# A change to a kernel

A Trainium2 kernel in raw Bass. Each change is traced through the code before it is run; then its result is given, and at the end why.

## The inputs

The reference program's inputs, by name, type and shape:

~~~text
x: float32 [64, 64, 128]
ctx_512: float32 [64, 64, 64]
itok_BxS2xS_0_7: int32 [64, 64, 64]
L0_xattn_Wq: float32 [128, 1024]
L0_xattn_Wk: float32 [64, 1024]
L0_xattn_Wv: float32 [64, 1024]
L0_xattn_Wo: float32 [1024, 128]
L0_xattn_bo: float32 [128]
L0_ffn_Wg: float32 [8, 128]
L0_ffn_routing_bias: float32 [8]
L0_ffn_W1: float32 [8, 341, 128]
L0_ffn_W2: float32 [8, 341, 128]
L0_ffn_W3: float32 [8, 128, 341]
L0_ffn_Ws1: float32 [341, 128]
L0_ffn_Ws2: float32 [341, 128]
L0_ffn_Ws3: float32 [128, 341]
L1_xattn_proj_in: float32 [8, 256, 128]
L1_xattn_proj_out: float32 [8, 128, 256]
L1_ffn_w_gate: float32 [512, 128]
L1_ffn_w_up: float32 [512, 128]
L1_ffn_w_down: float32 [128, 512]
~~~

## The kernel

This version passes the check below. Parts that the changes do not touch are left out, as marked.

~~~python
import concourse.bass as bass
from concourse import mybir
from contextlib import ExitStack
fp32 = mybir.dt.float32
f32r = mybir.dt.float32r
bf16 = mybir.dt.bfloat16
int32 = mybir.dt.int32
ALU = mybir.AluOpType
ACT = mybir.ActivationFunctionType
AX = mybir.AxisListType
B, S, D = 64, 64, 128
DC = 64
TOK = B * S
P = 128
TILES = TOK // P
CT = 4
CHUNKS = TILES // CT
CW = CT * P
BPT = P // S
HEADS, HD = 16, 64
HP = HEADS // 2
# ... lines 22 to 28 stand in the diff
ROUND = 1.5 * 2.0 ** 23
class Self:
    def __init__(self, eng, sem):
        self.eng, self.sem, self.n = eng, sem, 0
    def done(self, ins):
        ins.then_inc(self.sem, 1)
        self.n += 1
    def wait(self):
        self.eng.wait_ge(self.sem, self.n)
    def clear(self):
        self.wait()
        self.eng.sem_clear(self.sem)
        self.n = 0
class Ring:
    def __init__(self, banks, full, free, mid=None):
        self.banks, self.full, self.free, self.mid = banks, full, free, mid
    def bank(self, k):
        return self.banks[k % len(self.banks)]
    def wait_free(self, eng, n):
        eng.wait_ge(self.free, n + 1)
    def wait_full(self, eng, n):
        eng.wait_ge(self.full, n + 1)
    def wait_mid(self, eng, n):
        eng.wait_ge(self.mid, n + 1)
    def wait_read(self, eng, n):
        eng.wait_ge(self.free, n + 1 + len(self.banks))
def raw(ap):
    return ap.bitcast(fp32)
def kernel_program(nc, x, ctx_in, itok, Wq, Wk, Wv, Wo, bo, Wg, rbias, W1, W2, W3, Ws1, Ws2, Ws3,
                   p_in, p_out, w_gate, w_up, w_down, out, phases=4):
    top = ExitStack()
    with top:
        def sb(stack, name, shape, dt=fp32):
            return stack.enter_context(nc.sbuf_tensor(name, shape, dt))
        def sem(stack, name):
            return stack.enter_context(nc.semaphore(name))
        X = sb(top, "X", [P, TILES, D])
# ... lines 66 to 76 stand in the diff
        def residual(dve, me, bs, ag, got, c, free):
            part = X[:, bass.ds(c * CT, CT), :]
            me.done(dve.tensor_tensor(part, got[:, :].rearrange("p (t d) -> p t d", t=CT), part, ALU.add))
# ... lines 80 to 111 left out
        with p1:
            GH, GL = (sb(p1, n, [P, HP, P], f32r) for n in ("GH", "GL"))
            VH, VL = (sb(p1, n, [P, HP, P], f32r) for n in ("VH", "VL"))
# ... lines 115 to 117 left out
            sel = sb(p1, "sel", [2 * HEADS, HP, 2, S], bf16)
            bs, ag = sb(p1, "bs", [P, CT, 6]), sb(p1, "ag", [P, CT, 2])
            p0 = ExitStack()
            with p0:
# ... lines 122 to 129 left out
                s_mm, s_hi, s_lo, s_me, s_pool = (sem(p0, n) for n in ("s0_mm", "s0_hi", "s0_lo", "s0_me", "s0_pool"))
                wkT_bank, wvT_bank = (bank[i][:, :].rearrange("p (h c) -> p h c", h=HP) for i in (2, 3))
                with nc.Block() as block:
                    @block.sync
                    def _(sp):
                        sp.dma_start(wq[:, :, :], Wq.rearrange("i (h c) -> i h c", h=HP)).then_inc(s_w, 16)
                        sp.dma_start(wk[:, :, :], Wk.rearrange("i (h c) -> i h c", h=HP)).then_inc(s_w, 16)
                        for q in range(4):
                            n = TILES // 4
                            sp.dma_start(X[:, q * n:(q + 1) * n, :], x_t[:, q * n:(q + 1) * n, :]).then_inc(s_x[q // 2], 16)
# ... lines 140 to 231 left out
            with ExitStack() as st1:
                XH, XL = (sb(st1, n, [P, CW], f32r) for n in ("XH", "XL"))
# ... lines 234 to 316 left out
                with nc.Block() as block:
                    @block.sync
                    def _(sp):
# ... lines 320 to 328 left out
                        for j in range(CT):
                            load_v(0, j)
# ... lines 331 to 342 stand in the diff
                            for j in range(CT):
                                sp.wait_ge(O.full, pv_item(c - 1, j) + 3)
# ... lines 345 to 351 left out
                    def _(pe):
                        def do(stage, j, base, k, c, needs=None):
# ... lines 354 to 394 left out
                            elif stage == "scoresT":
# ... lines 396 to 398 left out
                                for i in range(2):
                                    T.wait_free(pe, n + i)
                                    to = T.bank(k + i)[:, :].rearrange("p (h q) -> p h q", h=4)
# ... lines 402 to 571 left out
        def turn_weights(name, st, s_in, loads, items):
            K = Ring(bank[0:6], sem(st, name + "_full"), sem(st, name + "_free"), sem(st, name + "_high"))
            with nc.Block() as block:
                @block.sync
                def _(sp):
                    sp.wait_ge(s_in, 16 * loads)
                @block.tensor
                def _(pe):
# ... lines 580 to 586 left out
                def _(act):
                    for n, (parts, rows, cols, hi, lo) in enumerate(items):
                        K.wait_full(act, n)
                        act.copy(hi, K.bank(n)[0:rows, 0:cols]).then_inc(K.mid, 1)
                @block.vector
                def _(dve):
                    dve.sem_inc(K.free, len(K.banks))
# ... lines 594 to 736 stand in the diff
                            ins.then_inc(R.full, 1)
                        elif stage == "normT":
                            pe.wait_ge(s_xn, c + 1)
                            R.wait_free(pe, v)
                            for j in range(CT):
# ... lines 742 to 750 stand in the diff
                    act_dev(act)
# ... lines 752 to 880 stand in the diff
                            ins = pe.matmul(R.bank(0)[:, j * 2 * ER:(j + 1) * 2 * ER], x_[:, j * P:(j + 1) * P], self.wgT[:, :],
                                            start=(m == 0), stop=(m == 1))
                    ins.then_inc(R.full, 1)
                elif stage == "weightsT":
# ... lines 885 to 891 stand in the diff
                    act.wait_ge(self.s_sub, c + 1)
                    act.activation(self.ex[:, :, :], self.ex[:, :, :], ACT.Exp).then_inc(self.s_exp, 1)
            def on_vector(self, dve, me, stage, R, n, c):
                if stage == "weights":
                    self.rank(dve, me, R, n)
                elif stage == "exp":
# ... lines 898 to 906 stand in the diff
                got = R.bank(0)[:, 0:CT * 2 * ER].rearrange("p (t h e) -> p t h e", t=CT, h=2)
                R.wait_full(dve, n)
# ... lines 909 to 930 left out
            def weigh(self, dve, me, c):
                ex = self.ex
                dve.wait_ge(self.s_exp, c + 1)
                me.done(dve.scalar_tensor_tensor(self.w0[:, :, :], self.w0[:, :, :], float(TOPK), ex[:, :, :], ALU.is_lt, ALU.mult))
                me.wait()
                me.done(dve.tensor_reduce(self.total[:, :], self.w0[:, :, :], AX.X, ALU.add))
# ... lines 937 to 948 stand in the diff
                self.chl = sb(st, "chl", [P, CHUNKS, CW], f32r)
                self.masked = sb(st, "masked", [P, 2, CW], f32r)
                ones = sb(st, "ones3f", [P, P])
# ... lines 952 to 956 left out
                with nc.Block() as block:
                    @block.sync
                    def _(sp):
                        for part, done in ((slice(0, nb), self.s_first), (slice(nb, TILES * BPT), self.s_rest)):
                            for h in (0, S):
                                sp.dma_start(self.cn[h:h + S, part, :], ck[:, part, :]).then_inc(done, 16)
                                sp.dma_start(self.names[h:h + S, part, :], ik[:, part, :]).then_inc(done, 16)
                    @block.gpsimd
                    def _(pool):
                        pool.memset(ones[:, :], 1.0).then_inc(self.s_one, 1)
                    @block.vector
                    def _(dve):
                        dve.wait_ge(self.s_one, 1)
                        dve.tensor_copy(self.ones[:, :], ones[:, :]).then_inc(self.s_one, 1)
                        dve.wait_ge(self.s_one, 2)
            def of(self, c, h=0):
                nb = CT * BPT
# ... lines 974 to 983 stand in the diff
                if stage == "names":
                    self.here(act, c)
                    act.copy(self.chl[:, c, :], self.of(c)).then_inc(self.s_copied, 1)
# ... lines 987 to 992 left out
            def mask(self, dve, e, c, WBK):
# ... lines 994 to 1000 left out
                dve.scalar_tensor_tensor(self.masked[:, e % 2, :], names, float(e), raw(self.chl[:, c, :]),
                                         ALU.is_equal, ALU.mult).then_inc(self.s_mask, 1)
        pin_n = sb(top, "pin_n", [P, E1 * D1 // P, D])
        pout_n = sb(top, "pout_n", [D, E1, D1])
        q_n = [sb(top, "wgate_n", [P, I1 // P, D]), sb(top, "wup_n", [P, I1 // P, D]), sb(top, "wdown_n", [D, I1])]
# ... lines 1006 to 1024 stand in the diff
                        sp.dma_start(pin_n[:, :, :], p_in.rearrange("e (h p) i -> p (e h) i", p=P)).then_inc(s_w1, 16)
                        sp.dma_start(pout_n[:, :, :], p_out.rearrange("e i d -> i e d")).then_inc(s_w1, 16)
                        sp.dma_start(q_n[0][:, :, :], w_gate.rearrange("(k p) i -> p k i", p=P)).then_inc(s_w1, 16)
                        sp.dma_start(q_n[1][:, :, :], w_up.rearrange("(k p) i -> p k i", p=P)).then_inc(s_w1, 16)
                        sp.dma_start(q_n[2][:, :], w_down).then_inc(s_w1, 16)
# ... lines 1030 to 1045 stand in the diff
                POH, POL = (sb(st3, n, [P, E1 * D1 // P, D], f32r) for n in ("POH", "POL"))
                items = []
                for u in range(0, E1 * D1 // P, 4):
                    items.append(([(i * P, P, pin_n[:, u + i, :]) for i in range(4)], D, 4 * P,
                                  PIH[:, u * P:(u + 4) * P], PIL[:, u * P:(u + 4) * P]))
                    flat = lambda w: w[:, u:u + 4, :].rearrange("p u d -> p (u d)")
                    items.append(([(i * D, D, pout_n[:, (u + i) // 2, (u + i) % 2 * P:((u + i) % 2 + 1) * P]) for i in range(4)],
                                  P, 4 * D, flat(POH), flat(POL)))
# ... lines 1054 to 1061 stand in the diff
                WQ = [sb(st4, n, [P, 4, P if n == "WQd" else P], bf16) for n in ("WQg", "WQu", "WQd")]
                ones = sb(st4, "ones4", [P, P])
# ... lines 1064 to 1066 left out
                s_one, s_abs, s_sum, s_wi, s_wtb, s_wq, s_me = (
# ... lines 1068 to 1070 left out
                with nc.Block() as block:
                    @block.gpsimd
                    def _(pool):
                        pool.memset(ones[:, :], 1.0).then_inc(s_one, 1)
                    @block.tensor
                    def _(pe):
# ... lines 1077 to 1086 left out
                    def _(act):
# ... lines 1088 to 1093 left out
                    def _(dve):
# ... lines 1095 to 1124 left out
                T = Ring(bank[4:6], sem(st4, "turn_full"), sem(st4, "turn_free"))
# ... lines 1126 to 1291 left out
                    def _(sp):
                        for q in range(4):
                            n = TILES // 4
                            sp.dma_start(out_t[:, q * n:(q + 1) * n, :], X[:, q * n:(q + 1) * n, :]).then_inc(s_out, 16)
                        sp.wait_ge(s_out, 64)
# ... lines 1297 to 1312 left out
~~~

## The check

Each version is built for the chip and then run in the instruction-level simulator with its race detector on. The run must end, and the outputs must be finite and agree with the reference within bounds. A version can fail by a data race, a semaphore race, a deadlock, NaN or inf, wrong values, a read of memory that it has not written, or a refusal by the build. The simulator fills memory that was never written with NaN and refuses most reads of bytes that still belong to an earlier tile.

## Change 1, to the kernel above

~~~diff
--- before.py
+++ after.py
@@ -22,7 +22,14 @@
 E0, H0 = 9, D * 2 * 4 // 3
 ER = E0 - 1
 TOPK = 4
-HK = [(k, min(P, H0 - k)) for k in range(0, H0, P)]
+MAIN = H0 // P
+REST = H0 - MAIN * P
+RU = -(-E0 * REST // P)
+NU0 = E0 * MAIN + RU
+REST_LAST = E0 * REST - (RU - 1) * P
+REST_PIECES = [[(e, max(0, m * P - e * REST), min(REST, (m + 1) * P - e * REST) - max(0, m * P - e * REST),
+                 max(0, e * REST - m * P)) for e in range(E0) if e * REST < (m + 1) * P and (e + 1) * REST > m * P]
+               for m in range(RU)]
 E1, D1 = 8, 256
 I1 = 512
 EPS = 1e-5
@@ -66,11 +73,11 @@
         MV = sb(top, "MV", [P, TILES, 2])
         ident = sb(top, "ident", [P, P])
         identb = sb(top, "identb", [P, P], bf16)
-        w1n, w2n = (sb(top, n, [P, E0, len(HK), D]) for n in ("w1n", "w2n"))
-        w3n = sb(top, "w3n", [D, E0, H0])
+        w1n, w2n = (sb(top, n, [P, NU0, D]) for n in ("w1n", "w2n"))
+        w3n = sb(top, "w3n", [D, NU0 * P])
         wgn, rb_bc = sb(top, "wgn", [ER, D]), sb(top, "rb_bc", [P, ER])
         s_w0 = sem(top, "s_w0")
-        W0_LOADS = 2 * len(HK) * 2 + 4
+        W0_LOADS = 2 * (4 + sum(len(pieces) for pieces in REST_PIECES)) + 6
         bank = [top.enter_context(nc.psum_tensor(f"bank{i}", [P, 512], fp32)) for i in range(8)]
         x_t = x.rearrange("b s d -> (b s) d").rearrange("(t p) d -> p t d", p=P)
         out_t = out.rearrange("b s d -> (b s) d").rearrange("(t p) d -> p t d", p=P)
@@ -331,12 +338,24 @@
                         sp.wait_ge(R.full, 4)
                         load_t(1)
                         for to, shared, routed in ((w1n, Ws1, W1), (w2n, Ws2, W2)):
-                            for k, (h, n) in enumerate(HK):
-                                sp.dma_start(to[0:n, 0, k, :], shared[h:h + n, :]).then_inc(s_w0, 16)
-                                sp.dma_start(to[0:n, 1:E0, k, :],
-                                             routed[:, h:h + n, :].rearrange("e h d -> h e d")).then_inc(s_w0, 16)
-                        sp.dma_start(w3n[:, 0, :], Ws3).then_inc(s_w0, 16)
-                        sp.dma_start(w3n[:, 1:E0, :], W3.rearrange("e d h -> d e h")).then_inc(s_w0, 16)
+                            for k in range(MAIN):
+                                h = slice(k * P, (k + 1) * P)
+                                sp.dma_start(to[:, k, :], shared[h, :]).then_inc(s_w0, 16)
+                                sp.dma_start(to[:, MAIN:E0 * MAIN, :].rearrange("p (e k) d -> p e k d", k=MAIN)[:, :, k, :],
+                                             routed[:, h, :].rearrange("e h d -> h e d")).then_inc(s_w0, 16)
+                            for m, pieces in enumerate(REST_PIECES):
+                                for e, first, n, at in pieces:
+                                    h = slice(MAIN * P + first, MAIN * P + first + n)
+                                    sp.dma_start(to[at:at + n, E0 * MAIN + m, :],
+                                                 routed[e - 1, h, :] if e else shared[h, :]).then_inc(s_w0, 16)
+                        main, rest = slice(0, MAIN * P), slice(MAIN * P, H0)
+                        r0 = E0 * MAIN * P
+                        sp.dma_start(w3n[:, main], Ws3[:, main]).then_inc(s_w0, 16)
+                        sp.dma_start(w3n[:, r0:r0 + REST], Ws3[:, rest]).then_inc(s_w0, 16)
+                        sp.dma_start(w3n[:, MAIN * P:r0].rearrange("d (e h) -> d e h", e=ER),
+                                     W3[:, :, main].rearrange("e d h -> d e h")).then_inc(s_w0, 16)
+                        sp.dma_start(w3n[:, r0 + REST:r0 + E0 * REST].rearrange("d (e h) -> d e h", e=ER),
+                                     W3[:, :, rest].rearrange("e d h -> d e h")).then_inc(s_w0, 16)
                         sp.dma_start(wgn[:, :], Wg).then_inc(s_w0, 16)
                         sp.dma_start(rb_bc[:, :], rbias.rearrange("(a e) -> a e", a=1).to_broadcast([P, ER])).then_inc(s_w0, 16)
                         def refill(c):
@@ -594,143 +613,125 @@
                     for n, (parts, rows, cols, hi, lo) in enumerate(items):
                         K.wait_mid(dve, n)
                         dve.tensor_tensor(lo, K.bank(n)[0:rows, 0:cols], raw(hi), ALU.subtract).then_inc(K.free, 1)
-        def make_selector(st, name, n):
-            f, r = sb(st, name + "f", [n, n, P]), sb(st, name, [n, n, P], f32r)
-            s = sem(st, name + "_made")
-            with nc.Block() as block:
-                @block.gpsimd
-                def _(pool):
-                    pool.memset(f[:, :, :], 0.0).then_inc(s, 1)
-                    pool.wait_ge(s, 1)
-                    pool.affine_select(out=f[:, :, :], in_=f[:, :, :], compare_op=ALU.not_equal, fill=1.0, base=0,
-                                       pattern=[[-1, n], [0, P]], channel_multiplier=1).then_inc(s, 1)
-                @block.vector
-                def _(dve):
-                    dve.wait_ge(s, 2)
-                    dve.tensor_copy(r[:, :, :], f[:, :, :]).then_inc(s, 1)
-                    dve.wait_ge(s, 3)
-            return r
-        def experts_phase(tag, st, nexp, nparts, up, down, rows, first_w, gates):
+        HALF = 64
+        def experts_phase(tag, st, NU, up, down, rows, weighted, gates):
             glu = len(up(0)) == 2
-            NU, NW = nexp * nparts, nexp - first_w
-            XH, XL = (sb(st, n + tag, [P, CW], f32r) for n in ("XH", "XL"))
+            NS = max(w for w in weighted if w is not None) + 1
+            NG = sum(w is not None for w in weighted)
+            user = [[u for u in range(NU) if weighted[u] == s] for s in range(NS)]
+            HD = 3 if glu else 4
+            LAG, TURN = (3, 1) if glu else (4, 2)
+            NORM, NORMT = (8, 12) if glu else (6, 9)
+            assert NU % HD == 0 and NU % 4 == 0 and NS % 2 == 0 and CHUNKS % 2 == 0
+            XH, XL = ([sb(st, f"{n}{tag}{q}", [P, CW], f32r) for q in range(2)] for n in ("XH", "XL"))
             xn, stt = sb(st, "xn" + tag, [P, CT, D]), sb(st, "stt" + tag, [P, CT, 2])
             bs, ag = sb(st, "bs" + tag, [P, CT, 6]), sb(st, "ag" + tag, [P, CT, 2])
             act1 = sb(st, "act1" + tag, [P, 2, CW]) if glu else None
-            prod = sb(st, "prod" + tag, [P, 2, CW]) if glu else None
-            HD = 3 if glu else 4
-            assert NU % HD == 0
+            hid = sb(st, "hid" + tag, [P, HD, CW])
             HH, HL = (sb(st, n + tag, [P, HD, CW], f32r) for n in ("HH", "HL"))
             WB = sb(st, "WB" + tag, [P, 2, CW])
-            tmp, acc = sb(st, "tmp" + tag, [P, 2, CW]), sb(st, "acc" + tag, [P, CW])
+            acc = sb(st, "acc" + tag, [P, CW])
             dve_dev, act_dev = finish_deviation(st, tag)
-            U1 = Ring(bank[0:2] if glu else bank[0:4], sem(st, "u1_full" + tag), sem(st, "u1_free" + tag), sem(st, "u1_high" + tag))
+            U1 = Ring(bank[0:2] if glu else bank[0:4], sem(st, "u1_full" + tag), sem(st, "u1_free" + tag))
             U2 = Ring(bank[2:4], sem(st, "u2_full" + tag), sem(st, "u2_free" + tag))
             EO = Ring(bank[4:6], None, sem(st, "eo_free" + tag))
             R = Ring(bank[6:7], sem(st, "r_full" + tag), sem(st, "r_free" + tag), sem(st, "r_high" + tag))
             WBK = Ring(bank[7:8], sem(st, "wb_full" + tag), sem(st, "wb_free" + tag))
-            s_me, s_pool, s_xn, s_hi, s_lo, s_down, s_acc = (
-                sem(st, n + tag) for n in ("me", "pool", "x_normal", "h_high", "h_low", "down_done", "acc_added"))
-            LAG = 3
-            WEIGH = nparts + LAG
-            NORM = max(NU - 8, NU // 2)
-            def again(v, n, odd):
-                return n if odd and v == 0 else n - 1
+            s_me, s_xn, s_gated, s_hi, s_lo, s_down = (
+                sem(st, n + tag) for n in ("me", "x_normal", "hidden_weighted", "h_high", "h_low", "down_done"))
+            RI = gates.items
+            def r_item(c, i):
+                return RI * c + RI - 2 + i
+            def x_item(c):
+                return 0 if isinstance(c, int) and c == 0 else r_item(c - 1, 1)
             def wait_count(eng, sem_, value):
                 if not (isinstance(value, int) and value <= 0):
                     eng.wait_ge(sem_, value)
-            RI = gates.items
-            def r_item(c, i):
-                return RI * c + i
-            def x_item(c):
-                return 0 if isinstance(c, int) and c == 0 else r_item(c, -1)
-            def place_free(eng, v, n):
-                wait_count(eng, s_down, n + 1 - HD)
-            def order(c, first, last, do):
-                for v in range(NU + LAG + 1):
-                    if v < NU:
-                        do("up", v, c)
-                    if v == 1 and not first:
-                        do("back", r_item(c, 0), c - 1)
-                    for stage, step, i, ahead in gates.stages:
-                        if v == step and not (ahead and last):
-                            do(stage, r_item(c, i), c + 1 if ahead else c)
-                    if v == NORM and not last:
-                        do("norm", 0, c + 1)
-                    if v == NU and not last:
-                        do("normT", r_item(c, RI - 1), c + 1)
-                    if 0 <= v - 1 < NU:
-                        do("hidden", v - 1, c)
-                    if 0 <= v - LAG < NU:
-                        do("down", v - LAG, c)
-                    e, k = divmod(v, nparts)
-                    if k == 0 and gates.masks and e < nexp:
-                        do("mask", e, c)
-                    e, k = divmod(v - nparts, nparts)
-                    if k == 0 and first_w <= e < nexp:
-                        do("spread", e, c)
-                    e, k = divmod(v - WEIGH, nparts)
-                    if k == 0 and 0 <= e < nexp:
-                        do("weigh", e, c)
+            def gated(c, u):
+                return c * NG + sum(w is not None for w in weighted[:u + 1])
+            def order(c, q, first, last, do):
+                def past(stage, u):
+                    if u >= 0:
+                        do(stage, u, c, q)
+                    elif not first:
+                        do(stage, NU + u, c - 1, 1 - q)
+                for v in range(NU):
+                    do("up", v, c, q)
+                    for s in range(NS):
+                        if gates.masks and user[s][0] - 2 == v:
+                            do("mask", s, c, q)
+                        if gates.masks and user[s][0] - 2 == v - NU and not last:
+                            do("mask", s, c + 1, 1 - q)
+                        if user[s][0] - 1 == v:
+                            do("spread", s, c, q)
+                        if user[s][0] - 1 == v - NU and not last:
+                            do("spread", s, c + 1, 1 - q)
+                    past("hidden", v - TURN)
+                    past("down", v - LAG)
+                    if v == LAG and not first:
+                        do("collect", 0, c - 1, 1 - q)
+                    if v == LAG + 2 and not first:
+                        do("back", r_item(c, 0), c - 1, 1 - q)
+                    if not last:
+                        if v == NORM:
+                            do("norm", 0, c + 1, 1 - q)
+                        if v == NORMT:
+                            do("normT", r_item(c, 1), c + 1, 1 - q)
+                        for stage, step, i in gates.stages:
+                            if v == step:
+                                do(stage, r_item(c, i), c + 1, 1 - q)
             def run(eng, do, clear=lambda: None):
-                for stage in gates.ahead:
-                    do(stage, 0, 0)
-                do("norm", 0, 0)
-                do("normT", 0, 0)
-                order(0, True, False, do)
+                do("norm", 0, 0, 0)
+                do("normT", 0, 0, 0)
+                for stage, item in gates.first:
+                    do(stage, item, 0, 0)
+                if gates.masks:
+                    do("mask", 0, 0, 0)
+                    if user[0][0] == 0:
+                        do("spread", 0, 0, 0)
+                order(0, 0, True, False, do)
                 clear()
-                with eng.Fori(1, CHUNKS - 1) as c:
-                    order(c, False, False, do)
+                with eng.Fori(0, CHUNKS // 2 - 1) as i:
+                    order(i * 2 + 1, 1, False, False, do)
+                    order(i * 2 + 2, 0, False, False, do)
                     clear()
-                order(CHUNKS - 1, False, True, do)
-                do("back", r_item(CHUNKS - 1, RI - 1), CHUNKS - 1)
-            def on_pool(v):
-                return glu and v % 3 == 1
-            def low_part(eng, v, n):
-                place_free(eng, v, n)
-                eng.wait_ge(s_hi, n + 1)
-                wait_count(eng, s_lo, n)
-                m = rows(v)
-                eng.tensor_tensor(HL[0:m, v % HD, :], prod[0:m, v % 2, :], raw(HH[0:m, v % HD, :]),
-                                  ALU.subtract).then_inc(s_lo, 1)
+                order(CHUNKS - 1, 1, False, True, do)
+                for v in range(LAG):
+                    if NU - TURN + v < NU:
+                        do("hidden", NU - TURN + v, CHUNKS - 1, 1)
+                    do("down", NU - LAG + v, CHUNKS - 1, 1)
+                do("collect", 0, CHUNKS - 1, 1)
+                do("back", r_item(CHUNKS - 1, 1), CHUNKS - 1, 1)
             with nc.Block() as block:
                 @block.tensor
                 def _(pe):
-                    def do(stage, v, c):
+                    def do(stage, v, c, q):
+                        n = c * NU + v
                         if stage == "up":
-                            n = c * NU + v
                             if v == 0:
                                 R.wait_read(pe, x_item(c))
                             for i, (hi, lo) in enumerate(up(v)):
                                 U = (U1, U2)[i]
-                                wait_count(pe, U.free, again(v, n, NU % 2) + 2 if glu else n + 1)
+                                U.wait_free(pe, n)
                                 for m, (w, x_) in enumerate(((hi, XH), (lo, XH), (hi, XL))):
-                                    ins = pe.matmul(U.bank(v)[0:rows(v), :], w, x_[:, :], start=(m == 0), stop=(m == 2))
+                                    ins = pe.matmul(U.bank(v)[0:rows(v), :], w, x_[q][:, :], start=(m == 0), stop=(m == 2))
                                 ins.then_inc(U.full, 1)
                         elif stage == "down":
-                            n = c * NU + v
-                            e, k = divmod(v, nparts)
-                            if glu:
-                                pe.wait_ge(s_lo, n + 1)
-                            else:
-                                U1.wait_read(pe, n)
-                            if k == 0:
-                                wait_count(pe, EO.free, again(e, c * nexp + e, nexp % 2) + 2)
+                            pe.wait_ge(s_lo, n + 1)
+                            if v == 0:
+                                EO.wait_free(pe, c)
                             hi, lo = down(v)
                             for m, (w, h) in enumerate(((hi, HH), (lo, HH), (hi, HL))):
-                                ins = pe.matmul(EO.bank(e)[:, :], w, h[0:rows(v), v % HD, :],
-                                                start=(k == 0 and m == 0), stop=(k == nparts - 1 and m == 2))
+                                ins = pe.matmul(EO.bank(q)[:, :], w, h[0:rows(v), v % HD, :],
+                                                start=(v == 0 and m == 0), stop=(v == NU - 1 and m == 2))
                             ins.then_inc(s_down, 1)
                         elif stage == "spread":
-                            n = c * NW + v - first_w
-                            gates.ready(pe, R, v, n, r_item(c, gates.turned))
-                            WBK.wait_free(pe, n)
-                            pairs = gates.products(v - first_w)
-                            for m, (w, x_) in enumerate(pairs):
-                                ins = pe.matmul(WBK.bank(0)[:, :], w, x_, start=(m == 0), stop=(m == len(pairs) - 1))
-                            ins.then_inc(WBK.full, 1)
+                            gates.ready(pe, R, v, c)
+                            WBK.wait_free(pe, c * NS + v)
+                            w, x_ = gates.product(v)
+                            pe.matmul(WBK.bank(0)[:, :], w, x_, start=True, stop=True).then_inc(WBK.full, 1)
                         elif stage == "back":
-                            pe.wait_ge(s_acc, (c + 1) * (nexp - 1))
+                            EO.wait_read(pe, c)
                             R.wait_free(pe, v)
                             for j in range(CT):
                                 ins = pe.transpose(R.bank(0)[:, j * P:(j + 1) * P], acc[:, j * P:(j + 1) * P], ident[:, :])
@@ -742,9 +743,7 @@
                                 ins = pe.transpose(R.bank(0)[:, j * P:(j + 1) * P], xn[:, j, :], ident[:, :])
                             ins.then_inc(R.full, 1)
                         else:
-                            if stage == "weights":
-                                R.wait_read(pe, x_item(c))
-                            gates.on_tensor(pe, stage, R, v, c, XH, XL)
+                            gates.on_tensor(pe, stage, R, v, c, XH[q], XL[q])
                     run(pe, do)
                 @block.scalar
                 def _(act):
@@ -752,129 +751,152 @@
                     if glu:
                         act.sem_inc(U1.free, 2)
                     act.sem_inc(WBK.free, 1)
-                    def do(stage, v, c):
+                    act.sem_inc(EO.free, 2)
+                    def do(stage, v, c, q):
                         n = c * NU + v
                         if stage == "up":
                             m = rows(v)
-                            U1.wait_full(act, n)
                             if glu:
-                                wait_count(act, U2.free, again(v, n, NU % 2) + 2)
+                                U2.wait_free(act, n)
+                                U1.wait_full(act, n)
                                 act.activation(act1[0:m, v % 2, :], U1.bank(v)[0:m, :], ACT.Silu).then_inc(U1.free, 1)
                             else:
-                                place_free(act, v, n)
-                                act.activation(HH[0:m, v % HD, :], U1.bank(v)[0:m, :], ACT.Relu).then_inc(U1.mid, 1)
-                        elif stage == "hidden" and glu:
+                                wait_count(act, s_lo, n + 1 - HD)
+                                U1.wait_full(act, n)
+                                act.activation(hid[0:m, v % HD, :], U1.bank(v)[0:m, :], ACT.Relu).then_inc(U1.free, 1)
+                        elif stage == "hidden":
                             m = rows(v)
-                            U2.wait_read(act, n)
-                            place_free(act, v, n)
-                            act.copy(HH[0:m, v % HD, :], prod[0:m, v % 2, :]).then_inc(s_hi, 1)
+                            wait_count(act, s_down, n + 1 - HD)
+                            if weighted[v] is None:
+                                U2.wait_read(act, n)
+                            else:
+                                act.wait_ge(s_gated, gated(c, v))
+                            act.copy(HH[0:m, v % HD, :], hid[0:m, v % HD, :]).then_inc(s_hi, 1)
                         elif stage == "spread":
-                            n = c * NW + v - first_w
-                            WBK.wait_full(act, n)
-                            EO_done = c * nexp + v - 1
-                            wait_count(act, EO.free, EO_done + 2)
-                            act.copy(WB[:, (v - first_w) % 2, :], WBK.bank(0)[:, :]).then_inc(WBK.free, 1)
+                            if v >= 2:
+                                act.wait_ge(s_gated, gated(c, user[v - 2][-1]))
+                            elif not (isinstance(c, int) and c == 0):
+                                act.wait_ge(s_gated, gated(c - 1, user[NS + v - 2][-1]))
+                            WBK.wait_full(act, c * NS + v)
+                            act.copy(WB[:, v % 2, :], WBK.bank(0)[:, :]).then_inc(WBK.free, 1)
+                        elif stage == "collect":
+                            if not (isinstance(c, int) and c == 0):
+                                R.wait_full(act, r_item(c, 0))
+                            act.wait_ge(s_down, (c + 1) * NU)
+                            act.copy(acc[:, :], EO.bank(q)[:, :]).then_inc(EO.free, 1)
                         elif stage == "normT":
                             R.wait_full(act, v)
-                            act.copy(XH[:, :], R.bank(0)[:, :]).then_inc(R.mid, 1)
+                            act.copy(XH[q][:, :], R.bank(0)[:, :]).then_inc(R.mid, 1)
                         else:
                             gates.on_scalar(act, stage, c)
                     run(act, do)
                 @block.gpsimd
                 def _(pool):
-                    def do(stage, v, c):
-                        e = v
-                        if stage == "weigh" and e > 0:
-                            EO.wait_read(pool, c * nexp + e)
-                            wait_count(pool, s_acc, c * (nexp - 1) + e - 1)
-                            pool.tensor_tensor(acc[:, :], acc[:, :], tmp[:, e % 2, :], ALU.add).then_inc(s_acc, 1)
-                        elif stage == "hidden" and on_pool(v):
-                            low_part(pool, v, c * NU + v)
+                    def do(stage, v, c, q):
+                        if stage == "up" and weighted[v] is not None:
+                            m, s = rows(v), weighted[v]
+                            (U2 if glu else U1).wait_read(pool, c * NU + v)
+                            WBK.wait_read(pool, c * NS + s)
+                            pool.tensor_tensor(hid[0:m, v % HD, :], hid[0:m, v % HD, :], WB[0:m, s % 2, :],
+                                               ALU.mult).then_inc(s_gated, 1)
                     run(pool, do)
                 @block.vector
                 def _(dve):
                     me = Self(dve, s_me)
                     dve.sem_inc(R.free, 1)
-                    dve.sem_inc(EO.free, 2)
                     dve.sem_inc(U2.free if glu else U1.free, 2 if glu else 4)
                     dve_dev(dve, me)
-                    r_low = [0]
-                    def do(stage, v, c):
+                    def do(stage, v, c, q):
                         n = c * NU + v
-                        if stage == "up":
+                        if stage == "up" and glu:
                             m = rows(v)
-                            if glu:
-                                U1.wait_read(dve, n)
-                                U2.wait_full(dve, n)
-                                wait_count(dve, s_hi, again(v, n, NU % 2))
-                                wait_count(dve, s_lo, again(v, n, NU % 2))
-                                dve.tensor_tensor(prod[0:m, v % 2, :], U2.bank(v)[0:m, :], act1[0:m, v % 2, :],
-                                                  ALU.mult).then_inc(U2.free, 1)
-                            else:
-                                place_free(dve, v, n)
-                                U1.wait_mid(dve, n)
-                                dve.scalar_tensor_tensor(HL[0:m, v % HD, :], U1.bank(v)[0:m, :], 0.0,
-                                                         raw(HH[0:m, v % HD, :]), ALU.max,
-                                                         ALU.subtract).then_inc(U1.free, 1)
-                        elif stage == "hidden" and glu and not on_pool(v):
-                            low_part(dve, v, n)
-                        elif stage == "weigh":
-                            if v > 0:
-                                wait_count(dve, s_acc, c * (nexp - 1) + max(v - 2, 0))
-                            if v >= first_w:
-                                WBK.wait_read(dve, c * NW + v - first_w)
-                            dve.wait_ge(s_down, c * NU + (v + 1) * nparts)
-                            to = tmp[:, v % 2, :] if v else acc[:, :]
-                            if v < first_w:
-                                ins = dve.tensor_copy(to, EO.bank(v)[:, :])
-                            else:
-                                ins = dve.tensor_tensor(to, EO.bank(v)[:, :], WB[:, (v - first_w) % 2, :], ALU.mult)
-                            ins.then_inc(EO.free, 1)
+                            wait_count(dve, s_lo, n + 1 - HD)
+                            U1.wait_read(dve, n)
+                            U2.wait_full(dve, n)
+                            dve.tensor_tensor(hid[0:m, v % HD, :], U2.bank(v)[0:m, :], act1[0:m, v % 2, :],
+                                              ALU.mult).then_inc(U2.free, 1)
+                        elif stage == "hidden":
+                            m = rows(v)
+                            wait_count(dve, s_down, n + 1 - HD)
+                            dve.wait_ge(s_hi, n + 1)
+                            dve.tensor_tensor(HL[0:m, v % HD, :], hid[0:m, v % HD, :], raw(HH[0:m, v % HD, :]),
+                                              ALU.subtract).then_inc(s_lo, 1)
                         elif stage == "norm":
                             normalise(dve, me, stt, xn, c, s_xn)
                         elif stage == "normT":
-                            R.wait_mid(dve, x_number(c))
-                            dve.tensor_tensor(XL[:, :], R.bank(0)[:, :], raw(XH[:, :]), ALU.subtract).then_inc(R.free, 1)
+                            R.wait_mid(dve, c)
+                            dve.tensor_tensor(XL[q][:, :], R.bank(0)[:, :], raw(XH[q][:, :]), ALU.subtract).then_inc(R.free, 1)
                         elif stage == "back":
                             R.wait_full(dve, v)
                             residual(dve, me, bs, ag, R.bank(0), c, R.free)
                         elif stage == "mask":
                             gates.mask(dve, v, c, WBK)
+                        elif stage in ("up", "spread", "down", "collect"):
+                            pass
                         else:
                             gates.on_vector(dve, me, stage, R, v, c)
                     run(dve, do, me.clear)
                     me.wait()
-        def x_number(c):
-            return c
         class Router:
-            items, turned, masks, ahead = 4, 2, False, ()
-            stages = (("weights", 1, 1, False), ("exp", 2, 0, False), ("weightsT", 5, 2, False))
+            items, masks, first = 4, False, (("weights", 1), ("exp", 0), ("weightsT", 2))
+            stages = (("weights", 13, 2), ("exp", 14, 0), ("weightsT", NU0 - 1, 3))
             def __init__(self, st, wgT):
                 self.wgT = wgT
-                self.sel = make_selector(st, "sel_e", ER)
-                self.wtok = sb(st, "wtok", [P, CT, ER])
-                self.WTH, self.WTL = (sb(st, n, [ER, CW], f32r) for n in ("WTH", "WTL"))
+                self.wtok = sb(st, "wtok", [P, CT, 2, HALF])
+                self.WT = sb(st, "WT", [2 * HALF, CW], f32r)
+                self.sel = sb(st, "sel_e", [2 * HALF, ER + RU, P], f32r)
                 self.s_wtok = sem(st, "w_ready")
                 self.lg, self.ex, self.w0 = (sb(st, n, [P, CT, ER]) for n in ("logits", "exps", "w_raw"))
                 self.mx, self.total = sb(st, "mx", [P, CT]), sb(st, "w_total", [P, CT])
                 self.gt, self.eq = (sb(st, n, [P, CT, ER, ER]) for n in ("gt", "eq"))
                 self.lower = sb(st, "lower", [P, ER, ER])
                 self.s_sub, self.s_exp, self.s_tri = (sem(st, n) for n in ("s_sub", "s_exp", "s_tri"))
-                with nc.Block() as block:
-                    @block.gpsimd
-                    def _(pool):
-                        pool.memset(self.lower[:, :, :], 1.0).then_inc(self.s_tri, 1)
-                        pool.wait_ge(self.s_tri, 1)
-                        pool.affine_select(out=self.lower[:, :, :], in_=self.lower[:, :, :], compare_op=ALU.is_gt,
-                                           fill=0.0, base=0, pattern=[[1, ER], [-1, ER]],
-                                           channel_multiplier=0).then_inc(self.s_tri, 1)
-            def ready(self, pe, R, e, n, turned):
-                if e == E0 - ER:
-                    R.wait_read(pe, turned)
-            def products(self, e):
-                return [(self.sel[:, e, :], self.WTH[:, :]), (self.sel[:, e, :], self.WTL[:, :])]
+                tmp = ExitStack()
+                with tmp:
+                    f, g = sb(tmp, "sel_f", [2 * HALF, ER + RU, P]), sb(tmp, "sel_g", [2 * HALF, RU, P])
+                    s_p, s_f = sem(tmp, "sel_pool"), sem(tmp, "sel_made")
+                    with nc.Block() as block:
+                        @block.gpsimd
+                        def _(pool):
+                            me = Self(pool, s_p)
+                            pool.memset(self.lower[:, :, :], 1.0).then_inc(self.s_tri, 1)
+                            pool.wait_ge(self.s_tri, 1)
+                            pool.affine_select(out=self.lower[:, :, :], in_=self.lower[:, :, :], compare_op=ALU.is_gt,
+                                               fill=0.0, base=0, pattern=[[1, ER], [-1, ER]],
+                                               channel_multiplier=0).then_inc(self.s_tri, 1)
+                            me.done(pool.memset(self.wtok[:, :, :, :], 0.0))
+                            me.wait()
+                            me.done(pool.memset(self.wtok[:, :, :, 0:1], 1.0))
+                            me.done(pool.memset(f[:, 0:ER, :], 0.0))
+                            me.done(pool.memset(f[:, ER:ER + RU, :], 1.0))
+                            me.done(pool.memset(g[:, :, :], 1.0))
+                            me.wait()
+                            for base in (0, HALF):
+                                me.done(pool.affine_select(out=f[:, 0:ER, :], in_=f[:, 0:ER, :], compare_op=ALU.not_equal,
+                                                           fill=1.0, base=-1 - base, pattern=[[-1, ER], [0, P]],
+                                                           channel_multiplier=1))
+                                me.wait()
+                            for to, base in ((f[:, ER:ER + RU, :], 0), (g[:, :, :], HALF * REST)):
+                                me.done(pool.affine_select(out=to, in_=to, compare_op=ALU.is_ge, fill=0.0, base=base,
+                                                           pattern=[[P, RU], [1, P]], channel_multiplier=-REST))
+                                me.wait()
+                                me.done(pool.affine_select(out=to, in_=to, compare_op=ALU.is_ge, fill=0.0, base=REST - 1 - base,
+                                                           pattern=[[-P, RU], [-1, P]], channel_multiplier=REST))
+                                me.wait()
+                            pool.tensor_tensor(f[:, ER:ER + RU, :], f[:, ER:ER + RU, :], g[:, :, :], ALU.add).then_inc(s_f, 1)
+                        @block.vector
+                        def _(dve):
+                            dve.wait_ge(s_f, 1)
+                            dve.tensor_copy(self.sel[:, :, :], f[:, :, :]).then_inc(s_f, 1)
+                            dve.wait_ge(s_f, 2)
+            def ready(self, pe, R, s, c):
+                if s == 0:
+                    R.wait_read(pe, 2 if isinstance(c, int) and c == 0 else 4 * c + 1)
+            def product(self, s):
+                return self.sel[:, s, :], self.WT[:, :]
             def on_tensor(self, pe, stage, R, n, c, XH, XL):
                 if stage == "weights":
+                    R.wait_read(pe, n - 1)
                     R.wait_free(pe, n)
                     for j in range(CT):
                         for m, x_ in enumerate((XH, XL)):
@@ -885,7 +907,8 @@
                     pe.wait_ge(self.s_wtok, c + 1)
                     R.wait_free(pe, n)
                     for j in range(CT):
-                        ins = pe.transpose(R.bank(0)[0:ER, j * P:(j + 1) * P], self.wtok[:, j, :], ident[:, :])
+                        ins = pe.transpose(R.bank(0)[0:2 * HALF, j * P:(j + 1) * P],
+                                           self.wtok[:, j, :, :].rearrange("p a e -> p (a e)"), ident[:, :])
                     ins.then_inc(R.full, 1)
             def on_scalar(self, act, stage, c):
                 if stage == "exp":
@@ -898,9 +921,10 @@
                     self.weigh(dve, me, c)
                 elif stage == "weightsT":
                     R.wait_full(dve, n)
-                    me.done(dve.tensor_copy(self.WTH[:, :], R.bank(0)[0:ER, :]))
+                    me.done(dve.tensor_copy(self.WT[:, :], R.bank(0)[0:2 * HALF, :]))
                     me.wait()
-                    dve.tensor_tensor(self.WTL[:, :], R.bank(0)[0:ER, :], raw(self.WTH[:, :]), ALU.subtract).then_inc(R.free, 1)
+                    lower = self.WT[HALF:2 * HALF, :]
+                    dve.tensor_tensor(lower, R.bank(0)[HALF:2 * HALF, :], raw(lower), ALU.subtract).then_inc(R.free, 1)
             def rank(self, dve, me, R, n):
                 lg, ex = self.lg, self.ex
                 wide = [P, CT, ER, ER]
@@ -937,12 +961,15 @@
                 me.wait()
                 me.done(dve.reciprocal(self.total[:, :], self.total[:, :]))
                 me.wait()
-                dve.tensor_tensor(self.wtok[:, :, :], self.w0[:, :, :],
-                                  self.total[:, :].rearrange("p (t a) -> p t a", a=1).to_broadcast([P, CT, ER]),
-                                  ALU.mult).then_inc(self.s_wtok, 1)
+                for a in range(2):
+                    ins = dve.tensor_tensor(self.wtok[:, :, a, 1:1 + ER], self.w0[:, :, :],
+                                            self.total[:, :].rearrange("p (t a) -> p t a", a=1).to_broadcast([P, CT, ER]),
+                                            ALU.mult)
+                    if a:
+                        ins.then_inc(self.s_wtok, 1)
         class Gates:
-            items, turned, masks, ahead = 2, 0, True, ("names",)
-            stages = (("names", 10, 0, True),)
+            items, masks, first = 2, True, (("names", 0),)
+            stages = (("names", 11, 0),)
             def __init__(self, st):
                 self.names = sb(st, "names", [P, TILES * BPT, S], int32)
                 self.cn = sb(st, "cn", [P, TILES * BPT, S])
@@ -974,10 +1001,10 @@
                 return self.cn[h:P, bass.ds(c * nb, nb), :].rearrange("k b s -> k (b s)")
             def here(self, eng, c):
                 eng.wait_ge(*((self.s_first, 64) if isinstance(c, int) and c == 0 else (self.s_rest, 64)))
-            def ready(self, pe, R, e, n, turned):
-                pe.wait_ge(self.s_mask, n + 1)
-            def products(self, e):
-                return [(self.ones[:, :], self.masked[:, e % 2, :])]
+            def ready(self, pe, R, s, c):
+                pe.wait_ge(self.s_mask, c * E1 + s + 1)
+            def product(self, s):
+                return self.ones[:, :], self.masked[:, s % 2, :]
             def on_tensor(self, pe, stage, R, n, c, XH, XL):
                 pass
             def on_scalar(self, act, stage, c):
@@ -1006,19 +1033,26 @@
         s_w1 = sem(top, "s_w1")
         if phases >= 2:
             with ExitStack() as st2:
-                W1H, W1L, W2H, W2L = (sb(st2, n, [D, E0, H0], f32r) for n in ("W1H", "W1L", "W2H", "W2L"))
-                W3H, W3L = (sb(st2, n, [P, len(HK), E0, D], f32r) for n in ("W3H", "W3L"))
+                W1H, W1L, W2H, W2L = (sb(st2, n, [D, NU0, P], f32r) for n in ("W1H", "W1L", "W2H", "W2L"))
+                W3H, W3L = (sb(st2, n, [P, NU0, D], f32r) for n in ("W3H", "W3L"))
                 wgT = sb(st2, "wgT", [D, 2 * ER], f32r)
+                rows = lambda u: REST_LAST if u == NU0 - 1 else P
                 items = [([(0, ER, wgn[:, :])], P, ER, wgT[:, 0:ER], wgT[:, ER:2 * ER])]
-                for src, hi, lo in ((w1n, W1H, W1L), (w2n, W2H, W2L)):
-                    for e in range(E0):
-                        items.append(([(h, n, src[0:n, e, k, :]) for k, (h, n) in enumerate(HK)], D, H0,
-                                      hi[:, e, :], lo[:, e, :]))
-                for k, (h, n) in enumerate(HK):
-                    for e in range(0, E0, 4):
-                        m = min(4, E0 - e)
-                        flat = lambda w: w[0:n, k, e:e + m, :].rearrange("p e d -> p (e d)")
-                        items.append(([(i * D, D, w3n[:, e + i, h:h + n]) for i in range(m)], n, m * D, flat(W3H), flat(W3L)))
+                for u0 in range(0, NU0, 4):
+                    for src, hi, lo in ((w1n, W1H, W1L), (w2n, W2H, W2L)):
+                        flat = lambda w: w[:, u0:u0 + 4, :].rearrange("d u h -> d (u h)")[:, 0:3 * P + rows(u0 + 3)]
+                        items.append(([(i * P, rows(u0 + i), src[0:rows(u0 + i), u0 + i, :]) for i in range(4)],
+                                      D, 3 * P + rows(u0 + 3), flat(hi), flat(lo)))
+                    n = rows(u0 + 3)
+                    part = lambda w, m, r: w[0:r, u0:u0 + m, :].rearrange("p u d -> p (u d)")
+                    if n == P:
+                        items.append(([(i * D, D, w3n[:, (u0 + i) * P:(u0 + i + 1) * P]) for i in range(4)],
+                                      P, 4 * D, part(W3H, 4, P), part(W3L, 4, P)))
+                    else:
+                        items.append(([(i * D, D, w3n[:, (u0 + i) * P:(u0 + i + 1) * P]) for i in range(3)],
+                                      P, 3 * D, part(W3H, 3, P), part(W3L, 3, P)))
+                        u = NU0 - 1
+                        items.append(([(0, D, w3n[:, u * P:u * P + n])], n, D, W3H[0:n, u, :], W3L[0:n, u, :]))
                 with nc.Block() as block:
                     @block.sync
                     def _(sp):
@@ -1030,16 +1064,10 @@
                 with ExitStack() as st:
                     turn_weights("k0", st, s_w0, W0_LOADS, items)
                 gates = Router(st2, wgT)
-                def part(u):
-                    e, k = divmod(u, len(HK))
-                    return e, k, slice(HK[k][0], HK[k][0] + HK[k][1])
-                def up2(u):
-                    e, k, h = part(u)
-                    return [(W1H[:, e, h], W1L[:, e, h]), (W2H[:, e, h], W2L[:, e, h])]
-                def down2(u):
-                    e, k, h = part(u)
-                    return W3H[0:HK[k][1], k, e, :], W3L[0:HK[k][1], k, e, :]
-                experts_phase("2", st2, E0, len(HK), up2, down2, lambda u: HK[u % len(HK)][1], E0 - ER, gates)
+                up2 = lambda u: [(W1H[:, u, 0:rows(u)], W1L[:, u, 0:rows(u)]), (W2H[:, u, 0:rows(u)], W2L[:, u, 0:rows(u)])]
+                down2 = lambda u: (W3H[0:rows(u), u, :], W3L[0:rows(u), u, :])
+                weighted = [None] * MAIN + [e for e in range(ER) for _ in range(MAIN)] + [ER + m for m in range(RU)]
+                experts_phase("2", st2, NU0, up2, down2, rows, weighted, gates)
         if phases >= 3:
             with ExitStack() as st3:
                 PIH, PIL = (sb(st3, n, [D, E1 * D1], f32r) for n in ("PIH", "PIL"))
@@ -1054,8 +1082,8 @@
                 gates = Gates(st3)
                 with ExitStack() as st:
                     turn_weights("k1", st, s_w1, 5, items)
-                experts_phase("3", st3, E1, D1 // P, lambda u: [(PIH[:, u * P:(u + 1) * P], PIL[:, u * P:(u + 1) * P])],
-                              lambda u: (POH[:, u, :], POL[:, u, :]), lambda u: P, 0, gates)
+                experts_phase("3", st3, E1 * D1 // P, lambda u: [(PIH[:, u * P:(u + 1) * P], PIL[:, u * P:(u + 1) * P])],
+                              lambda u: (POH[:, u, :], POL[:, u, :]), lambda u: P, [u * P // D1 for u in range(E1 * D1 // P)], gates)
         if phases >= 4:
             with ExitStack() as st4:
                 NQ = 3
~~~

### Trace

**Step 1. Inventory, in the diff's order.**
- Constants: `HK` becomes `MAIN`, `REST`, `RU`, `NU0`, `REST_LAST`, `REST_PIECES`.
- `w1n`, `w2n`, `w3n` take unit layouts; `W0_LOADS` and the loads on `s_w0` change.
- `make_selector` is removed. `experts_phase` is rewritten: XH/XL doubled, new `hid`, `s_gated`, `collect`; `prod`, `tmp`, `s_acc` removed; EO holds a whole chunk.
- PE, ACT, Pool and DVE bodies follow the new order.
- Router: `wtok` [P,CT,2,64], one `WT`, `sel` of 14 slots, new waits.
- Gates: `ready`, `product`, step 11.
- Phase 2 and 3 callers: new `items`, `up2`, `down2`, `weighted`.

**Step 2. Constants and loads.** H0 = 341, so MAIN = 2, REST = 85, RU = 6, NU0 = 24, REST_LAST = 125. The spans of 85 meet those of 128 in 9 + 5 = 14 pieces. Each of w1n and w2n gets 4 + 14 loads; w3n gets four, plus wgn and rb_bc: 2·18 + 6 = 42 = `W0_LOADS`. The w3n columns end at 2304 + 765 = 3069; the last unit reads 2944 to 3069. Rows 125 to 127 of the last w1n unit are unwritten; `src[0:rows(u0 + i), u0 + i, :]` stops at 125.

**Step 3. Turned weights.** For u0 = 0 each w1/w2 item covers 512 columns; for u0 = 20 it covers 509. w3 items cover 4·128 columns, then 3·128 and a separate item of 125 rows. `up2` and `down2` read exactly `0:rows(u)`. No unwritten byte is reached.

**Step 4. Does the selector match the unit layout?** For s < 8, `base=-1 - base` puts ones at rows 1+s and 65+s. For rest unit m, f keeps 85k ≤ 128m + j < 85(k+1), and g has the same with k − 64. Row k = 0 is the shared expert, weight 1 from `wtok[:, :, :, 0:1]`. k = 9 matches only index 765 onward, outside the last 125 rows. Pool fills precede the selects by `me.wait()`, and every select is followed by one. The Trainium skill warns that Pool instructions are no barrier between Q7 cores; the partitions here stay the same and waits stand anyway.

**Step 5. WT.** The copy rounds all 128 rows; after `me.wait()` the lower 64 become value minus rounded value, row 64 becoming 0. One product therefore sums high and low parts. The subtract has one PSUM input and one SBUF input, both starting at partition 64. All of wtok is written, so the transpose reads no NaN.

**Step 6. Is the first half of wtok ordered before the PE transpose?** Only `if a:` increments `s_wtok`. Both are neighbouring VectorE instructions; the Trainium skill's VectorE page says the next operation starts after the pipeline empties, and ScalarE/VectorE queues are strict FIFO. The a = 1 completion therefore follows a = 0's. The page's stale-read warning concerns a same-engine reader, while the reader here is PE, behind the semaphore. A small doubt remains about the detector's view.

**Step 7. R items.** Router start: 0 normT, 1 weights, 2 weightsT. Chunk 0: 3, 4, 5. Chunk 1: 6 back, 7, 8, 9. Chunk 7: 30, then final back 31. Gates: 0; 1; 2, 3; ...; 14, 15. No gaps. For the Router and c ≥ 1, `x_item(c)` = 4c−1 is that chunk's normT. Weights waits n−1, also normT. Spread 0 waits 4c+1, the weightsT of chunk c. All agree.

**Step 8. Can weightsT of c+1 overwrite WT under a spread?** The last spread, s = 13 (unit 23), is issued at v = 22; weightsT at v = 23. DVE writes after R.full of the later transpose, and the skill states MATMULs complete in program order. Ordered.

**Step 9. GLU ring, HD = 3.** DVE writes hid slot n%3 after `s_lo` ≥ n−2, which follows n−3's gate, copy and subtract. Pool multiplies after U2.free ≥ n+3 and WBK.free ≥ cNS+s+2. ACT copies after `gated(c, v)`; the unweighted units 0 and 1 use `U2.wait_read` instead. HH and HL wait `s_down` ≥ n−2. act1 slot n%2 is protected by `U2.wait_free(act, n)`. NU = 24 keeps bank and slot parity across chunks.

**Step 10. WB and removed waits.** Spread v reuses slot v%2 after `user[v - 2][-1]`; across chunks NS = 14 (or 8) is even, so `NS + v - 2` is the same slot. Act at v = 20 for s = 11 needs unit 19 gated, whose spread was at v = 18: no cycle. The removed `s_acc` guarded acc; now collect waits `R.wait_full(act, r_item(c, 0))`, the back of chunk c−1. In the loop's first trip the register chunk 0 asks for R.full ≥ 3 (Router) or 1 (Gates), already met by start items.

**Step 11. EO.** PE waits free ≥ c+1 with two initial credits; bank(q) alternates by chunk. `start` occurs only at v = 0, and no second group uses bank 4 or 5 until collect frees it. Collect at v = LAG needs down 23, issued at v = 2 and needing DVE hidden 23 at v = 0. Back waits free ≥ c+3, which is two credits plus c+1 collects.

**Step 12. XH/XL halves.** normT of c+1 writes half 1−q; PE's earlier ups of c−1 precede its transpose in program order. The Fori covers chunks 1 to 6, with q = 1 and 0; the last uses q = 1. `me.clear` closes every trip with the count back to zero.

**Step 13. Phase 3, HD = 4, LAG 4, TURN 2.** Act up v needs hidden v−4, done at step v−2; hidden v−2 needs down v−6, issued at step v−2. U1.free has mixed writers, DVE's +4 and ACT's +1, but ACT's first follows PE's wait on the +4. Mask 0 of c+1 is at v = 14, spread 0 at v = 15, names at v = 11. The masked slot's wait stands in left-out lines 994 to 1000; its reader s−2 was issued at 2s−5, before mask s at 2s−2, so no cycle arises from a wait on it. Numbering c·8+s is unchanged.

**Step 14. Tail and space.** Tail for GLU: hidden 23 with down 21, then 22 and 23; Gates: hidden 14, 15 with down 12 to 15. Phase 2 shrinks overall; phase 3 grows about 5 KiB; no sum is taken.

**Step 15. Weighing.** No fault closed as real. The riskiest new access is Pool's in-place multiply of hid against WB reuse, closed by `act.wait_ge(self...)`'s counterpart in the spread stage, `act.wait_ge(s_gated, gated(c, user[v - 2][-1]))`. Remaining risk lies in the unsignalled wtok half and the unseen mask waits. The forecast is a pass.

Verdict before the run: it passes the check (chance of passing: 83 in 100).

### Result

The version passed the check.

## Why change 1 passed

A near version deadlocked:

~~~text
DeadlockException: Deadlock detected!
simulate(): machine quiescent with 16 timeline(s) still parked — deadlock:
  Core 0: DVE waits for PE, PE waits for DVE.
  The program has branches, so an instruction said to be still to come may never run.
  Core 0: DVE is stuck at I-5576 (TensorCopy, kernel.py:924): r_full2 (Sem155) is 2 and must be >= 4. PE I-2453 (Matmult, kernel.py:910) would add 1, but comes 3 instructions after I-2450, where PE is stuck; 13 more instructions would add to it.
[cut]
~~~

From that version to this one:

~~~diff
--- before.py
+++ after.py
@@ -614,5 +614,5 @@
                         K.wait_mid(dve, n)
                         dve.tensor_tensor(lo, K.bank(n)[0:rows, 0:cols], raw(hi), ALU.subtract).then_inc(K.free, 1)
-        HALF = 32
+        HALF = 64
         def experts_phase(tag, st, NU, up, down, rows, weighted, gates):
             glu = len(up(0)) == 2
@@ -684,6 +684,6 @@
                 do("norm", 0, 0, 0)
                 do("normT", 0, 0, 0)
-                for i, stage in enumerate(gates.first):
-                    do(stage, i + 1 if stage != "exp" else 0, 0, 0)
+                for stage, item in gates.first:
+                    do(stage, item, 0, 0)
                 if gates.masks:
                     do("mask", 0, 0, 0)
@@ -839,5 +839,5 @@
                     me.wait()
         class Router:
-            items, masks, first = 4, False, ("weights", "exp", "weightsT")
+            items, masks, first = 4, False, (("weights", 1), ("exp", 0), ("weightsT", 2))
             stages = (("weights", 13, 2), ("exp", 14, 0), ("weightsT", NU0 - 1, 3))
             def __init__(self, st, wgT):
@@ -892,5 +892,5 @@
             def ready(self, pe, R, s, c):
                 if s == 0:
-                    R.wait_read(pe, 4 * c + 1)
+                    R.wait_read(pe, 2 if isinstance(c, int) and c == 0 else 4 * c + 1)
             def product(self, s):
                 return self.sel[:, s, :], self.WT[:, :]
@@ -969,5 +969,5 @@
                         ins.then_inc(self.s_wtok, 1)
         class Gates:
-            items, masks, first = 2, True, ("names",)
+            items, masks, first = 2, True, (("names", 0),)
             stages = (("names", 11, 0),)
             def __init__(self, st):
~~~

R is one bank, and its items are counted on `R.free` and `R.full`, so the start items must be numbered without a gap. Here `(("weights", 1), ("exp", 0), ("weightsT", 2))` follows `normT` at 0, and chunk 0 then continues with 3, 4, 5.

The near version computed `i + 1 if stage != "exp" else 0` over `enumerate`. `exp` took index 1, so `weightsT` got item 3 and item 2 never existed. `R.wait_free(pe, n)` then wants `R.free` ≥ 4, but one initial credit plus the reads of normT and weights gives 3. DVE's `R.wait_full(dve, n)` wants `R.full` ≥ 4. That is the message: `r_full2` "is 2 and must be >= 4", with PE's increment 3 instructions beyond its stop. The printed part of the message does not name PE's own semaphore; likely it is that `R.free` wait, since DVE, stuck at the copy, has already passed the instruction that raises `s_wtok`. The change of `HALF` in the same diff does not touch these counts.

The numbering also decides the gate read. In the passing code `R.wait_read(pe, 2 if isinstance(c, int) and c == 0 else 4 * c + 1)` waits for `R.free` ≥ 4 at chunk 0, after weightsT is read. The near version's `4 * c + 1` gives item 1, `R.free` ≥ 3, which the read of weights already meets. That by itself would leave the first spread's read of `WT` unordered with its write; not run, as the deadlock came first. The rule comes from the code's counts.

On a chip. No chip run of this version is shown, and a pass in the simulator leaves that open.

The trace in hindsight. The forecast was right. Step 7 decided it: it counted the start items as 0, 1, 2 without a gap.

Step 7 is false in "Spread 0 waits 4c+1, the weightsT of chunk c": at c = 0 that is item 1, weights. The code special-cases item 2, so the step passed over the line that matters.

Step 6 is incomplete in "says the next operation starts after the pipeline empties": the page says so, but adds that a next op which is not held starts earlier. The strict FIFO statement, which stands on the skill's PSUM page, remains.

Step 4 is false in "every select is followed by one": the select on `self.lower` is followed by an `s_tri` increment.

The pass settles the detector's view of the unsignalled `wtok` half and the unprinted mask waits, in the simulator. Step 13 rested partly on left-out lines.

To carry over. When ring items get explicit numbers in a prologue, list them against the bank's credits, and check the first chunk's waits separately from the steady formula.
